# A change to a kernel

A Trainium2 kernel in raw Bass. Each change is traced through the code before it is run; then its result is given, and at the end why.

## The inputs

The reference program's inputs, by name, type and shape:

~~~text
x: float32 [32, 64, 512]
ctx_4096: float32 [32, 64, 512]
L0_xattn_wq: float32 [512, 4096]
L0_xattn_wk: float32 [512, 1024]
L0_xattn_wv: float32 [512, 1024]
L0_xattn_wo: float32 [4096, 512]
L0_ffn_W0: bfloat16 [1792, 512]
L0_ffn_bias0: bfloat16 [1792]
L0_ffn_W1: bfloat16 [512, 1792]
L0_ffn_bias1: bfloat16 [512]
L1_xattn_Wq: float32 [512, 512]
L1_xattn_Wk: float32 [512, 128]
L1_xattn_Wv: float32 [512, 128]
L1_xattn_Wo: float32 [512, 512]
L1_ffn_weight: float32 [512, 512]
L1_ffn_bias: float32 [512]
L1_ffn_centroids: float32 [64, 512]
L1_ffn_assignments: int32 [512]
~~~

## The kernel

This version passes the check below. Parts that the changes do not touch are left out, as marked.

~~~python
import math
import concourse.bass as bass
from concourse import mybir
from contextlib import ExitStack
F32 = mybir.dt.float32
F16 = mybir.dt.float16
BF16 = mybir.dt.bfloat16
U32 = mybir.dt.uint32
I32 = mybir.dt.int32
ALU = mybir.AluOpType
ACT = mybir.ActivationFunctionType
AX = mybir.AxisListType
P = 128
BATCH, SEQ, DIM = 32, 64, 512
TOKENS = BATCH * SEQ
TILES = TOKENS // P
KC = DIM // P
BLOCK = 512
BLOCKS = TOKENS // BLOCK
BT = BLOCK // P
BB = BLOCK // SEQ
GROUPS, REP = 8, 4
HEAD0 = 128
HEAD1 = 16
# ... lines 25 to 40 left out
def quant_scales(dve, amax, scale, rec, tmp, step, base, part=(0, SCALE_STEPS)):
# ... lines 42 to 45 left out
    ops = (
# ... lines 47 to 49 left out
        lambda: tt(rest, first, top, ALU.subtract),
# ... lines 51 to 53 left out
        lambda: tt(top, scale, first, ALU.subtract),
# ... lines 55 to 58 left out
        lambda: stt(top, rem, BELOW, top, ALU.is_lt, ALU.subtract),
# ... lines 60 to 63 left out
    for n in range(*part):
        if n:
            dve.wait_ge(step, base + n)
        ops[n]().then_inc(step, 1)
# ... lines 68 to 80 left out
def fused_decoder_kernel(nc, x, ctx, wq0, wk0, wv0, wo0, w0, b0, w1, b1,
                         wq1, wk1, wv1, wo1, weight, bias, centroids, assignments, out):
    stack = ExitStack()
    with stack:
        def sb(where, name, shape, dt):
            return where.enter_context(nc.sbuf_tensor(name, shape, dt))
# ... lines 87 to 119 left out
        def ln_scales(dve, use, part):
# ... lines 121 to 123 left out
            for n, op in enumerate((lambda: dve.tensor_tensor(work[:, s], guess[:, s], guess[:, s], ALU.mult),
# ... lines 125 to 132 left out
        def ln_stats_vector(dve, use, parts, loaded=None):
            for part in parts:
# ... lines 135 to 138 left out
        def ln_stats_scalar(act, use, parts):
            for part in parts:
# ... lines 141 to 162 left out
        def scales_x(dve, part):
            dve.wait_ge(xa_done, part + 1)
            s = slice(part * BT, (part + 1) * BT)
# ... lines 166 to 177 left out
        def first_x_pool(pool):
            pool.wait_ge(x_sems["xsum"], 1)
            pool.tensor_tensor(VX, VX, MX, ALU.subtract).then_inc(x_sems["xq_done"], 1)
            pool.wait_ge(x_sems["xq_done"], 1)
            pool.tensor_tensor(QX, VX, xs[:, 0, :].unsqueeze(2).to_broadcast([P, KC, P]), ALU.mult).then_inc(x_sems["xqs_done"], 1)
# ... lines 183 to 202 left out
        def load_qkv(sp, g):
            sp.dma_start(SQ[:, :, :], wq0[:, bass.ds(g * NQH, NQH)].rearrange("(c p) n -> p c n", p=P)).then_inc(W["sq_ld"], 16)
            for i, w in enumerate((wk0, wv0)):
# ... lines 206 to 214 left out
        def low_q(dve, g):
            dve.wait_ge(W["qkv_hi"], g * 2 + 1)
            dve.scalar_tensor_tensor(out=WQ[:, 1, :, :], in0=SQ[:, :, :], scalar=WEIGHT_SCALE, in1=WQ[:, 0, :, :],
                                     op0=ALU.mult, op1=ALU.subtract).then_inc(W["qkv_lo"], 1)
        def low_kv(dve, g):
            dve.wait_ge(W["qkv_hi"], g * 2 + 2)
            dve.scalar_tensor_tensor(out=WKV[:, 1, :, :, :], in0=SKV[:, :, :, :], scalar=WEIGHT_SCALE, in1=WKV[:, 0, :, :, :],
                                     op0=ALU.mult, op1=ALU.subtract).then_inc(W["qkv_lo"], 1)
# ... lines 223 to 242 left out
        def load_kv1(sp):
            for i, w in enumerate((wk1, wv1)):
                sp.dma_start(SKV1[:, :, i, :], w.rearrange("(c p) n -> p c n", p=P)).then_inc(ld1["skv_ld"], 16)
        def project_kv1(pe, bank, blk, value):
            passes = [(k, ab) for ab in PASSES for k in range(KC)]
            for i in range(BT if value else 1):
                for n, (k, (a, b)) in enumerate(passes):
# ... lines 250 to 262 left out
        def low_kv1(dve, bank, blk, value):
            to, source = kv1_views(1, bank, blk, value)
            return dve.scalar_tensor_tensor(out=to, in0=source, scalar=UNSCALE, in1=kv1_views(0, bank, blk, value)[0],
                                            op0=ALU.mult, op1=ALU.subtract)
        kv1 = (SKV1, WKV1, KT1, V1, project_kv1, high_kv1, low_kv1)
        def load_weights1(sp):
            sp.dma_start(SQ1[:, :, :], wq1.rearrange("(c p) n -> p c n", p=P)).then_inc(ld1["sq_ld"], 16)
            for g in range(GROUPS):
                sp.dma_start(SO1[g * HEAD1:(g + 1) * HEAD1, :, :],
                             wo1[g * REP * HEAD1:(g + 1) * REP * HEAD1, :].rearrange("(j d) n -> d j n", d=HEAD1)).then_inc(ld1["so_ld"], 16)
# ... lines 273 to 275 left out
        with ExitStack() as ph:
# ... lines 277 to 283 left out
            tp_done = sem(ph, "p0_tp_done")
            hi_done = sem(ph, "p0_hi_done")
            lo_done = sem(ph, "p0_lo_done")
            ended = x_ld + c_ld + [ident_ready, xn_ready, tp_done, hi_done, lo_done]
# ... lines 288 to 290 left out
            def _(sp):
                for i in range(BLOCKS):
                    rows = slice(i * BLOCK, (i + 1) * BLOCK)
# ... lines 294 to 301 left out
            def _(pool):
                pool.memset(ident[:, :], 0.0).then_inc(ident_ready, 1)
                pool.wait_ge(ident_ready, 1)
                pool.affine_select(out=ident[:, :], in_=ident[:, :], compare_op=ALU.not_equal, fill=1.0,
                                   base=0, pattern=[[-1, P]], channel_multiplier=1).then_inc(ident_ready, 1)
                for i in range(TILES):
                    pool.wait_ge(stats_ready, i // BT + 1)
                    if i >= 2:
                        pool.wait_ge(tp_done, UNITS.index((1, i - 2)) + 1)
# ... lines 311 to 313 left out
            def _(pe):
                pe.wait_ge(ident_ready, 2)
                for n, (x_too, i) in enumerate(UNITS):
# ... lines 317 to 327 left out
                    last.then_inc(tp_done, 1)
# ... lines 329 to 334 left out
            def _(act):
                for n in range(2 * TILES):
                    if n % (2 * BT) == 0:
                        ln_stats_scalar(act, 0, (n // (2 * BT),))
                    act.wait_ge(tp_done, n + 1)
# ... lines 340 to 343 left out
            def _(dve):
                for n in range(2 * TILES):
# ... lines 346 to 348 left out
                    dve.tensor_tensor(dst(n, 1), bank(n), dst(n, 0), ALU.subtract).then_inc(lo_done, 1)
# ... lines 350 to 356 left out
        WQ1 = SH[:, :].bitcast(F16).rearrange("p (s j c g d) -> p s j (c g) d", s=2, j=REP, c=KC, g=GROUPS)
# ... lines 358 to 363 left out
def attention0(nc, sb, pb, sem, X, ident, XT, CT, w0, w1, w0t_dram, w1t_dram, ahead_of_ffn0,
               weights, weight_sems, loads, splits, piece, bits16, VW, first_x, ended):
    exp_scale = float(HEAD0) ** -0.5
    with ExitStack() as ph:
# ... lines 368 to 373 left out
        KT = sb(ph, "KT", [P, 2, BB, SEQ], F16)
        V = sb(ph, "V", [P, 2, 2, BT, HEAD0], F16)
# ... lines 376 to 379 left out
        OT = sb(ph, "OT", [P, 2, REP, BLOCK], F16)
# ... lines 381 to 391 left out
        names = ("o_hi o_lo sc_done pj_done pt_done pv_done xp_done "
                 "exp_done pj_hi e_hi ot_hi max_done sub_done sum_done rcp_done p_done pj_lo e_lo ot_lo x_acc "
                 "wb_ld wb2_ld wa_done wstep ww_done wcut wbits wm_done wsum wqs_done wq_done wt_done wt_hi wt_lo w_st")
        S = {n: sem(ph, "a0_" + n) for n in names.split()} | weight_sems
# ... lines 396 to 398 left out
        def prepared(t, last):
            return [] if last else [(n, lo, hi) for n, (at, lo, hi) in enumerate(PREP) if at == t]
# ... lines 401 to 403 left out
        def _(sp):
            for done in ended:
                sp.sem_clear(done)
            for g in range(GROUPS):
                for t in range(SPG):
                    for part, split in enumerate(("e_hi", "e_lo")):
# ... lines 410 to 412 left out
                    for n, lo, hi in prepared(t - 1, g == GROUPS - 1):
                        for part, split in enumerate(("wt_hi", "wt_lo")):
# ... lines 415 to 431 left out
        def _(pool):
            with pool.Fori(0, GROUPS - 1) as g:
                for n, (t, lo, hi) in enumerate(PREP):
                    v = VW[:, n, 0:hi - lo, :]
                    pool.wait_ge(S["wsum"], g * 2 + (n + 1))
                    pool.tensor_tensor(v, v, MW[:, 0:hi - lo, :], ALU.subtract).then_inc(S["wq_done"], 1)
                    pool.wait_ge(S["wq_done"], g * 2 + (n + 1))
                    pool.tensor_tensor(v, v, ws[:, lo:hi].unsqueeze(2).to_broadcast([P, hi - lo, P]), ALU.mult).then_inc(S["wqs_done"], 1)
            first_x[2](pool)
        @block.tensor
        def _(pe):
            def project(g, t, units):
                for u in units:
# ... lines 445 to 447 left out
                    if not (isinstance(g, int) and g == 0 and t == 0 and u < 2):
                        pe.wait_ge(S["pj_lo"], n_of(g, t, 6, u - 1))
                    tokens = slice(t * BLOCK, (t + 1) * BLOCK)
                    if u < 5:
                        for n, (k, (a, b)) in enumerate([(k, ab) for ab in PASSES for k in range(KC)]):
# ... lines 453 to 455 left out
                    else:
                        for i in range(BT):
                            for n, (k, (a, b)) in enumerate([(k, ab) for ab in PASSES for k in range(KC)]):
                                own = slice(t * BLOCK + i * P, t * BLOCK + (i + 1) * P)
                                last = pe.matmul(bank[:, i * P:(i + 1) * P], CT[:, a, k, own], WKV[:, b, k, 1, :],
                                                 start=n == 0, stop=n == 3 * KC - 1)
                    last.then_inc(S["pj_done"], 1)
            def scores(g, t):
                pe.wait_ge(S["pj_lo"], n_of(g, t, 6, 5))
                for jp in range(2):
                    for b in range(BB):
                        for n, (qa, ka) in enumerate(PASSES):
                            last = pe.matmul(sc[jp][:, b * SEQ:(b + 1) * SEQ], QT[:, qa, b, 2 * jp:2 * jp + 2, :],
                                             KT[:, ka, b, :], start=n == 0, stop=n == 2)
                    last.then_inc(S["sc_done"], 1)
            def weigh_values(g, t, pair):
                if pair == 0:
                    pe.wait_ge(S["pj_lo"], n_of(g, t, 6, 6))
                    pe.wait_ge(S["pt_done"], n_of(g, t, 32, 32))
                else:
                    pe.wait_ge(S["ot_lo"], n_of(g, t, 4, 2))
                for s in range(2):
                    for n, (a, b) in enumerate(PASSES):
                        for h in range(2):
                            rows = slice(h * SEQ, (h + 1) * SEQ)
# ... lines 481 to 483 left out
            def project_out(g, t):
                pe.wait_ge(S["o_lo"], g + 1)
                for i in range(BT):
                    pe.wait_ge(S["ot_lo"], n_of(g, t, 4, 2 * (i // 2) + 2))
                    if i >= 2:
                        pe.wait_ge(S["x_acc"], n_of(g, t, 4, i - 1))
                    for n, (j, (a, b)) in enumerate([(j, ab) for j in range(REP) for ab in PASSES]):
                        last = pe.matmul(xp[i % 2][:, :], OT[:, a, j, i * P:(i + 1) * P], WO[:, b, j, :],
# ... lines 492 to 512 left out
            with pe.Fori(0, GROUPS - 1) as g:
                group(g, False)
            group(GROUPS - 1, True)
# ... lines 516 to 521 left out
        def o_out(part, pair, h):
            return OT[:, part, :, pair * 256:(pair + 1) * 256].rearrange("p j (s b t) -> p b s j t", s=2, b=2)[:, h, :, :, :]
        @block.scalar
        def _(act):
# ... lines 526 to 537 left out
            def high(g, t, units):
                for u in units:
                    act.wait_ge(S["pj_done"], n_of(g, t, 6, u + 1))
                    if u < 4:
                        act.activation(QT[:, 0, :, u, :], q_bank(u), ACT.Copy, scale=UNSCALE).then_inc(S["pj_hi"], 1)
                    elif u == 4:
                        act.activation(KT[:, 0, :, :], q_bank(u), ACT.Copy, scale=UNSCALE).then_inc(S["pj_hi"], 1)
                    else:
                        act.activation(V[:, t % 2, 0, :, :], v_bank(), ACT.Copy, scale=UNSCALE).then_inc(S["pj_hi"], 1)
            def high_out(g, t, pair):
                act.wait_ge(S["pv_done"], n_of(g, t, 2, pair + 1))
                for h in range(2):
                    act.activation(o_out(0, pair, h), o_bank(h), ACT.Copy).then_inc(S["ot_hi"], 1)
            def group(g, last):
                for t in range(SPG):
# ... lines 553 to 564 left out
                    if t == 0:
                        act.wait_ge(S["so_ld"], g * 16 + 16)
                        act.wait_ge(S["xp_done"], g * (SPG * 4) + 1)
                        act.activation(WO[:, 0, :, :], SO[:, :, :], ACT.Copy, scale=WEIGHT_SCALE).then_inc(S["o_hi"], 1)
# ... lines 569 to 590 left out
                    if t == 1 and not last:
                        act.wait_ge(S["o_lo"], g + 1)
# ... lines 593 to 595 left out
                    if t == 1 and last:
                        act.wait_ge(S["w_st"], 32 * (GROUPS - 1) + 16)
                        act.wait_ge(S["qkv_lo"], 2 * GROUPS)
                        act.wait_ge(S["o_lo"], GROUPS)
# ... lines 600 to 606 left out
            with act.Fori(0, GROUPS - 1) as g:
                group(g, False)
            group(GROUPS - 1, True)
        @block.vector
        def _(dve):
            def low(g, t, u):
                dve.wait_ge(S["pj_hi"], n_of(g, t, 6, u + 1))
                if u < 5:
                    to = (QT[:, 1, :, u, :], QT[:, 0, :, u, :]) if u < 4 else (KT[:, 1, :, :], KT[:, 0, :, :])
                    dve.scalar_tensor_tensor(out=to[0], in0=q_bank(u), scalar=UNSCALE, in1=to[1],
                                             op0=ALU.mult, op1=ALU.subtract).then_inc(S["pj_lo"], 1)
                else:
                    dve.scalar_tensor_tensor(out=V[:, t % 2, 1, :, :], in0=v_bank(), scalar=UNSCALE, in1=V[:, t % 2, 0, :, :],
                                             op0=ALU.mult, op1=ALU.subtract).then_inc(S["pj_lo"], 1)
            def low_out(g, t, pair):
                for h in range(2):
                    dve.wait_ge(S["ot_hi"], n_of(g, t, 4, 2 * pair + h + 1))
                    dve.tensor_tensor(o_out(1, pair, h), o_bank(h), o_out(0, pair, h), ALU.subtract).then_inc(S["ot_lo"], 1)
            def amax_weights(g, half):
                cs = slice(half * 8, (half + 1) * 8)
# ... lines 627 to 635 left out
            def low_weights(g, n, lo, hi):
                dve.wait_ge(S["wt_hi"], g * 2 + (n + 1))
                dve.scalar_tensor_tensor(out=WH[:, 1, :, :], in0=VW[:, n, :, :], scalar=WEIGHT_SCALE, in1=WH[:, 0, :, :],
                                         op0=ALU.mult, op1=ALU.subtract).then_inc(S["wt_lo"], 1)
            def scores_less_max(g, t, jp):
                s3 = sc[jp][:, :].rearrange("p (b k) -> p b k", b=BB)
                dve.wait_ge(S["sc_done"], n_of(g, t, 2, jp + 1))
                dve.reduce_max(ST[:, 0, jp, :], s3, AX.X).then_inc(S["max_done"], 1)
                dve.wait_ge(S["max_done"], n_of(g, t, 2, jp + 1))
                dve.tensor_tensor(E[:, jp, :, :], s3, ST[:, 0, jp, :].unsqueeze(2).to_broadcast([P, BB, SEQ]),
                                  ALU.subtract).then_inc(S["sub_done"], 1)
# ... lines 647 to 652 left out
            def normalise(g, t, jp):
                dve.wait_ge(S["rcp_done"], n_of(g, t, 2, jp + 1))
                dve.tensor_tensor(E[:, jp, :, :], E[:, jp, :, :], ST[:, 2, jp, :].unsqueeze(2).to_broadcast([P, BB, SEQ]),
                                  ALU.mult).then_inc(S["p_done"], 1)
            def low_probs(g, t, jp):
                dve.wait_ge(S["e_hi"], n_of(g, t, 2, jp + 1))
                dve.tensor_tensor(EH[:, 1, jp, :], E[:, jp, :, :].rearrange("p b k -> p (b k)"), EH[:, 0, jp, :],
                                  ALU.subtract).then_inc(S["e_lo"], 1)
# ... lines 661 to 665 left out
            def last_block(g, t):
# ... lines 667 to 679 left out
                low_out(g, t, 0)
                low_out(g, t, 1)
# ... lines 682 to 690 left out
            def group(g, last):
                for t in range(SPG):
# ... lines 693 to 711 left out
                    if t == 0:
                        dve.wait_ge(S["o_hi"], g + 1)
                        dve.scalar_tensor_tensor(out=WO[:, 1, :, :], in0=SO[:, :, :], scalar=WEIGHT_SCALE, in1=WO[:, 0, :, :],
                                                 op0=ALU.mult, op1=ALU.subtract).then_inc(S["o_lo"], 1)
# ... lines 716 to 726 left out
                    low_out(g, t, 0)
                    if more:
                        low(*nxt, 5)
                    low_out(g, t, 1)
# ... lines 731 to 750 left out
            with dve.Fori(0, GROUPS - 1) as g:
                group(g, False)
            group(GROUPS - 1, True)
def ffn0(nc, sb, pb, sem, X, ident, ahead_of_ffn0, x_scales, x_buffers, x_sems, w1t_dram, b0, b1,
         loads1, ln_stats, SH, queries1, kv1, loaded1):
    with ExitStack() as ph:
# ... lines 757 to 783 left out
        S = {n: sem(ph, "f0_" + n) for n in names.split()} | x_sems | loaded1
# ... lines 785 to 788 left out
        def query_columns(j):
            return SQ1[:, :, :].rearrange("p k (g j d) -> p j (k g) d", g=GROUPS, j=REP)[:, j, :, :]
# ... lines 791 to 800 left out
        def steps(engine, step):
            for i in range(-1, 6):
                step((0, i))
            with engine.Fori(3, TILES // 2 - 1) as p:
                step((p, 0))
                step((p, 1))
            for i in range(TILES - 2, TILES + 3):
                step((0, i))
        @block.sync
        def _(sp):
# ... lines 811 to 813 left out
            def step(i):
# ... lines 815 to 822 left out
            for i in range(TILES + 1):
# ... lines 824 to 829 left out
                step((0, i))
        @block.tensor
        def _(pe):
            def first_product(i, qs):
                for q in qs:
# ... lines 835 to 839 left out
                    for n, (k, (a, b)) in enumerate([(k, ab) for ab in PASSES for k in range(KC)]):
# ... lines 841 to 863 left out
            def step(i):
# ... lines 865 to 880 left out
            steps(pe, step)
        @block.scalar
        def _(act):
# ... lines 884 to 930 left out
            def step(i):
# ... lines 932 to 967 left out
            steps(act, step)
        @block.vector
        def _(dve):
            def quant_x(i):
# ... lines 972 to 974 left out
                dve.tensor_tensor(VX[:, :, :], VX[:, :, :], MX[:, :, :], ALU.subtract).then_inc(S["xq_done"], 1)
# ... lines 976 to 984 left out
            def grid_d(i):
                sems = [S[n] for n in ("dw_done", "dcut", "dbits", "dm_done", "dsum")]
                for n, (a, b) in enumerate(HALVES):
                    to_grid(dve, VD[:, i[1] % 2, a:b, :], MD[:, a:b, :], sems, count(i, 2, n + 1), (0, 3))
                for n, (a, b) in enumerate(HALVES):
                    to_grid(dve, VD[:, i[1] % 2, a:b, :], MD[:, a:b, :], sems, count(i, 2, n + 1), (3, 4))
            def off_grid_d(i):
                r = i[1] % 2
                for n, (a, b) in enumerate(HALVES):
                    dve.wait_ge(S["dsum"], count(i, 2, n + 1))
                    dve.tensor_tensor(VD[:, r, a:b, :], VD[:, r, a:b, :], MD[:, a:b, :], ALU.subtract).then_inc(S["dq_done"], 1)
            def low_x(i):
                dve.wait_ge(S["xt_hi"], count(i, 1, 1))
                dve.tensor_tensor(XD[:, i[1] % 2, 1, :, :], xt[:, :].rearrange("p (k t) -> p k t", k=KC), XD[:, i[1] % 2, 0, :, :],
                                  ALU.subtract).then_inc(S["xt_lo"], 1)
            def low_d(i, n):
# ... lines 1001 to 1004 left out
                dve.tensor_tensor(HL[:, 1, a:b, :], VD[:, i[1] % 2, a:b, :], HL[:, 0, a:b, :],
                                  ALU.subtract).then_inc(S["dl_done"], 1)
# ... lines 1007 to 1015 left out
            def step(i):
# ... lines 1017 to 1030 left out
                if fixed(i) == TILES - 1:
                    dve.wait_ge(S["kvw_hi"], 1)
                    dve.scalar_tensor_tensor(out=WKV1[:, 1, :, :, :], in0=SKV1[:, :, :, :], scalar=WEIGHT_SCALE, in1=WKV1[:, 0, :, :, :],
                                             op0=ALU.mult, op1=ALU.subtract).then_inc(S["kvw_lo"], 1)
# ... lines 1035 to 1043 left out
                for n, piece in enumerate(x_pieces):
                    if fixed(i) == X3_STEPS[n]:
                        piece(dve, 3)
                if fixed(i) == TILES + 1:
                    low_keys_values((2, 3))
                    for j in range(REP):
                        dve.wait_ge(S["qw_hi"], j + 1)
                        dve.scalar_tensor_tensor(out=WQ1[:, 1, j, :, :], in0=query_columns(j), scalar=WEIGHT_SCALE, in1=WQ1[:, 0, j, :, :],
                                                 op0=ALU.mult, op1=ALU.subtract)
                for part in LN_STEPS.get(fixed(i), ()):
                    dve.wait_ge(S["x_done"], (part + 1) * BT)
                    stats_vector(dve, 2, (part,))
            steps(dve, step)
        @block.gpsimd
        def _(pool):
            def dequantise_x(i):
                if live(ahead(i, -1)):
                    pool.wait_ge(S["xt_done"], count(i, 1, 0))
                pool.wait_ge(S["xq_done"], count(i, 1, 1))
                pool.tensor_tensor(QX[:, :, :], VX[:, :, :], xs[:, nr(i), :].unsqueeze(2).to_broadcast([P, KC, P]),
                                   ALU.mult).then_inc(S["xqs_done"], 1)
            def add_x(i):
                pool.wait_ge(S["eb_done"], count(i, 1, 1))
                pool.tensor_tensor(X[:, nr(i), :], X[:, nr(i), :], EB[:, i[1] % 2, :], ALU.add).then_inc(S["x_done"], 1)
            def step(i):
                older, after = (ahead(i, by) for by in (-3, 2))
                if live(after):
                    dequantise_x(after)
                if live(older):
                    add_x(older)
            for zeros in (B0S, B1S):
                pool.memset(zeros[:, :], 0.0).then_inc(S["bias_zeroed"], 1)
            pool.memset(ones[:, :], 0.0).then_inc(S["ones_done"], 1)
            pool.wait_ge(S["ones_done"], 1)
            pool.memset(ones[0:1, :], 1.0).then_inc(S["ones_done"], 1)
            steps(pool, step)
def attention1(nc, sb, pb, sem, X, ident, CT, rstd, nmr, ln, SO, loaded, load_weights2, WQ, kv1, VW, piece, bits16):
    exp_scale = float(HEAD1) ** -0.5
    with ExitStack() as ph:
        _, _, KT, V, project_kv1, high_kv1, low_kv1 = kv1
# ... lines 1084 to 1090 stand in the diff
        RC = sb(ph, "RC1", [P, 2, 4, GROUPS], F32)
        RX = sb(ph, "RX1", [P, 4, GROUPS, HEAD1], F32)
        RS = sb(ph, "RS1", [P, DIM], F32)
        ON = sb(ph, "ON1", [P, DIM], F32)
        OT = sb(ph, "OT1", [P, 2, 2, REP, P], F16)
        XN = VW[:, 0, :, :].rearrange("p (t c) k -> p t (c k)", t=2)
        XO = VW[:, 1, :, :].rearrange("p (r c) n -> p r (c n)", r=2)
        words = bits16(CT)
        E, at = piece(words, 0, (4, GROUPS, SEQ), F32)
        EH, at = piece(words, at, (2, 4, GROUPS * SEQ), F16)
        PT = []
        for _ in range(2):
            buffer, at = piece(words, at, (2, 4, 4, P), F16)
# ... lines 1104 to 1110 stand in the diff
        stats_vector, stats_scalar, stats_ready, parts_before = ln
        block = ph.enter_context(nc.Block())
        AHEAD = 2 * BT
        UNITS = BLOCKS * REP
        def tp_bank(n):
            return (rt, ob)[n % 2] if n < AHEAD else rt
        def pj_bank(m):
# ... lines 1118 to 1123 stand in the diff
                        sp.wait_ge(S[split], 4 * t + 2 * b + 2)
                        if t >= 2:
# ... lines 1126 to 1131 stand in the diff
        @block.gpsimd
        def _(pool):
            def normal(n):
                pool.wait_ge(stats_ready, parts_before(2) + n // BT + 1)
                if n >= 2:
# ... lines 1137 to 1173 stand in the diff
                if t >= 2:
                    add_x(t - 2)
                if t + AHEAD < TILES:
                    normal(t + AHEAD)
# ... lines 1178 to 1190 stand in the diff
                pe.wait_ge(S["xn_done"], n + 1)
                if n >= AHEAD:
                    pe.wait_ge(S["r_out"], n - AHEAD)
                    pe.wait_ge(S["tp_lo"], n)
                elif n >= 2:
                    pe.wait_ge(S["tp_lo"], n - 1)
                for k in range(KC):
                    last = pe.transpose(tp_bank(n)[:, k * P:(k + 1) * P], XN[:, n % 2, k * P:(k + 1) * P], ident[:, :])
                last.then_inc(S["tp_done"], 1)
            def project(m):
                blk, u = m // REP, m % REP
                if u == 0:
                    pe.wait_ge(S["tp_lo"], blk * BT + BT)
                if m >= REP:
                    pe.wait_ge(S["pj_lo"], m)
                elif m >= 2:
                    pe.wait_ge(S["pj_lo"], m - 1)
                for n, (k, (a, b)) in enumerate([(k, ab) for ab in PASSES for k in range(KC)]):
                    w = WQ[:, a, u, k * GROUPS:(k + 1) * GROUPS, :].rearrange("p g d -> p (g d)")
                    last = pe.matmul(pj_bank(m)[:, :], w, XT[blk % 2][:, b, k, :], start=n == 0, stop=n == 3 * KC - 1)
                last.then_inc(S["pj_done"], 1)
# ... lines 1212 to 1218 stand in the diff
                    else:
                        pe.wait_ge(S["sub_done"], 4 * (t - 1) + u + 1)
                    for n, (qa, ka) in enumerate(PASSES):
                        last = pe.matmul(sc[u][:, :], QT[t // BT % 2][:, qa, 2 * (t % BT) + b, 2 * jp:2 * jp + 2, :],
                                         KM[:, t % 2, ka, :, b, :], start=n == 0, stop=n == 2)
                    last.then_inc(S["sc_done"], 1)
            def spread(t):
                pe.wait_ge(S["rx_done"], t + 1)
                pe.wait_ge(S["tp_lo"], min(t + AHEAD + 1, TILES))
                pe.wait_ge(S["r_out"], t)
                for u in range(4):
                    last = pe.transpose(rt[:, u * P:(u + 1) * P], RX[:, u, :, :].rearrange("p g d -> p (g d)"), ident[:, :])
                last.then_inc(S["r_done"], 1)
            def weigh_values(t, b):
                if b == 0:
                    pe.wait_ge(S["vm_done"], t + 1)
                    pe.wait_ge(S["on_done"], t)
                    if t == 0:
                        pe.wait_ge(S["tp_lo"], AHEAD)
                pe.wait_ge(S[f"pt{b}_done"], 32 * t + 32)
                for n, (va, pa) in enumerate(PASSES):
                    for gp in range(4):
                        last = pe.matmul(ob[gp * 32:(gp + 1) * 32, b * 256:(b + 1) * 256], VM[:, t % 2, va, b, gp, :],
                                         PT[t % 2][:, pa, 2 * b:2 * b + 2, gp, :], start=n == 0, stop=n == 2)
                last.then_inc(S["ot_done"], 1)
            def project_out(t):
                pe.wait_ge(S["ot_lo"], t + 1)
                pe.wait_ge(S["xp_out"], t)
                if t == 0:
                    pe.wait_ge(S["pj_lo"], REP)
                for n, (j, (a, b)) in enumerate([(j, ab) for j in range(REP) for ab in PASSES]):
                    last = pe.matmul(xp[:, :], OT[:, t % 2, a, j, :], WO[:, b, j, :], start=n == 0, stop=n == 3 * REP - 1)
                last.then_inc(S["xp_done"], 1)
            for unit in range(4):
                project_kv1(pe, sc[unit], 2 + unit // 2, unit % 2).then_inc(S["kv_done"], 1)
                if unit == 1:
                    for n in range(BT):
                        transposes(n)
            for m in range(REP):
                project(m)
            for n in range(BT, AHEAD):
                transposes(n)
            for t in range(TILES + 1):
                if t < TILES:
                    scores(t, (0, 1))
                if t >= 1:
                    weigh_values(t - 1, 0)
                if t < TILES:
                    scores(t, (2, 3))
                if t >= 1:
                    spread(t - 1)
                    weigh_values(t - 1, 1)
                if t + REP < UNITS:
                    project(t + REP)
                if t + AHEAD < TILES:
                    transposes(t + AHEAD)
                if t >= 1:
                    project_out(t - 1)
        @block.scalar
        def _(act):
            def high_x(n):
                act.wait_ge(S["tp_done"], n + 1)
                act.activation(XT[n // BT % 2][:, 0, :, n % BT * P:(n % BT + 1) * P],
                               tp_bank(n)[:, :].rearrange("p (k t) -> p k t", k=KC), ACT.Copy).then_inc(S["tp_hi"], 1)
            def high(m):
                act.wait_ge(S["pj_done"], m + 1)
                act.activation(QT[m // REP % 2][:, 0, :, m % REP, :], pj_bank(m)[:, :].rearrange("p (b t) -> p b t", b=BB),
                               ACT.Copy, scale=UNSCALE).then_inc(S["pj_hi"], 1)
            def high_keys_values(units):
                for unit in units:
                    act.wait_ge(S["kv_done"], 4 + unit + 1)
# ... lines 1290 to 1296 stand in the diff
                    act.wait_ge(S["kv_lo"], 4)
                for b in range(2):
                    for h in range(2):
                        src = V[b * 64:(b + 1) * 64, :, t, :].rearrange("p s (q h d) -> p s q h d", q=4, h=2)[:, :, :, h, :]
                        to = VM[h * 64:(h + 1) * 64, t % 2, :, b, :, h * HEAD1:(h + 1) * HEAD1]
                        last = act.activation(to, src, ACT.Copy)
                last.then_inc(S["vm_done"], 1)
            def exp(t, u):
                act.wait_ge(S["sub_done"], 4 * t + u + 1)
                act.activation(E[:, u, :, :], E[:, u, :, :], ACT.Exp, scale=exp_scale).then_inc(S["exp_done"], 1)
            def high_probs(t, u):
                act.wait_ge(S["exp_done"], 4 * t + u + 1)
                if t >= 1:
                    act.wait_ge(S[f"pt{u // 2}_done"], 32 * t)
                act.activation(EH[:, 0, u, :], E[:, u, :, :].rearrange("p g k -> p (g k)"), ACT.Copy).then_inc(S["e_hi"], 1)
            def widen(t):
                act.wait_ge(S["rcp_done"], 2 * t + 2)
                act.wait_ge(S["r_done"], t)
                act.activation(RX[:, :, :, :].rearrange("p u g d -> p (u g) d"),
                               RC[:, t % 2, :, :].rearrange("p u g -> p (u g)").unsqueeze(2).to_broadcast([P, 4 * GROUPS, HEAD1]),
                               ACT.Copy).then_inc(S["rx_done"], 1)
            def spread_out(t):
                act.wait_ge(S["r_done"], t + 1)
                act.wait_ge(S["on_done"], t)
                act.activation(RS[:, :], rt[:, :], ACT.Copy).then_inc(S["r_out"], 1)
            def high_out(t):
                act.wait_ge(S["on_done"], t + 1)
                if t >= 2:
                    act.wait_ge(S["xp_done"], t - 1)
                act.activation(OT[:, t % 2, 0, :, :].rearrange("p j (b t) -> p b j t", b=2),
                               ON[:, :].rearrange("p (b j t) -> p b j t", b=2, j=REP), ACT.Copy).then_inc(S["ot_hi"], 1)
            def out_x(t):
                act.wait_ge(S["xp_done"], t + 1)
                if t >= 2:
                    act.wait_ge(S["x_acc"], t - 1)
                act.activation(XO[:, t % 2, :], xp[:, :], ACT.Copy, scale=UNSCALE).then_inc(S["xp_out"], 1)
            high_keys_values((0, 1))
            for n in range(BT):
                high_x(n)
            high_keys_values((2, 3))
            stats_scalar(act, 2, (BLOCKS - 1,))
            act.wait_ge(S["so_ld"], 16 * GROUPS)
            act.activation(WO[:, 0, :, :], SO[:, :, :], ACT.Copy, scale=WEIGHT_SCALE).then_inc(S["o_hi"], 1)
# ... lines 1340 to 1342 left out
            for n in range(BT, AHEAD):
                high_x(n)
            for t in range(TILES + 1):
# ... lines 1346 to 1366 left out
                if t + AHEAD < TILES:
                    high_x(t + AHEAD)
# ... lines 1369 to 1372 left out
        def _(dve):
            def low_x(n):
                dve.wait_ge(S["tp_hi"], n + 1)
                own = slice(n % BT * P, (n % BT + 1) * P)
                dve.tensor_tensor(XT[n // BT % 2][:, 1, :, own], tp_bank(n)[:, :].rearrange("p (k t) -> p k t", k=KC),
                                  XT[n // BT % 2][:, 0, :, own], ALU.subtract).then_inc(S["tp_lo"], 1)
            def low(m):
                dve.wait_ge(S["pj_hi"], m + 1)
                to = QT[m // REP % 2]
                dve.scalar_tensor_tensor(out=to[:, 1, :, m % REP, :], in0=pj_bank(m)[:, :].rearrange("p (b t) -> p b t", b=BB),
                                         scalar=UNSCALE, in1=to[:, 0, :, m % REP, :],
                                         op0=ALU.mult, op1=ALU.subtract).then_inc(S["pj_lo"], 1)
            def low_keys_values(units):
                for unit in units:
                    dve.wait_ge(S["kv_hi"], 4 + unit + 1)
                    low_kv1(dve, sc[unit], 2 + unit // 2, unit % 2).then_inc(S["kv_lo"], 1)
            def scores_less_max(t, us):
                s3 = [sc[u][:, :].rearrange("p (g k) -> p g k", g=GROUPS) for u in range(4)]
                for u in us:
                    dve.wait_ge(S["sc_done"], 4 * t + u + 1)
                    dve.reduce_max(ST[:, 0, u, :], s3[u], AX.X).then_inc(S["max_done"], 1)
                for u in us:
                    dve.wait_ge(S["max_done"], 4 * t + u + 1)
                    if t >= 1:
                        dve.wait_ge(S["e_lo"], 4 * (t - 1) + u + 1)
                    dve.tensor_tensor(E[:, u, :, :], s3[u], ST[:, 0, u, :].unsqueeze(2).to_broadcast([P, GROUPS, SEQ]),
                                      ALU.subtract).then_inc(S["sub_done"], 1)
            def sums(t, b):
                us = slice(2 * b, 2 * b + 2)
                dve.wait_ge(S["exp_done"], 4 * t + 2 * b + 2)
                dve.reduce_sum(ST[:, 1, us, :], E[:, us, :, :], AX.X).then_inc(S["sum_done"], 1)
                dve.wait_ge(S["sum_done"], 2 * t + b + 1)
                if t >= 2:
                    dve.wait_ge(S["rx_done"], t - 1)
                dve.reciprocal(RC[:, t % 2, us, :], ST[:, 1, us, :]).then_inc(S["rcp_done"], 1)
            def normalise(t):
                dve.wait_ge(S["ot_done"], 2 * t + 2)
                dve.wait_ge(S["r_out"], t + 1)
# ... lines 1411 to 1421 stand in the diff
            low_keys_values((2, 3))
            stats_vector(dve, 2, (BLOCKS - 1,))
            dve.wait_ge(S["o_hi"], 1)
            dve.scalar_tensor_tensor(out=WO[:, 1, :, :], in0=SO[:, :, :], scalar=WEIGHT_SCALE, in1=WO[:, 0, :, :],
                                     op0=ALU.mult, op1=ALU.subtract).then_inc(S["o_lo"], 1)
            for m in range(REP):
                low(m)
            for n in range(BT, AHEAD):
                low_x(n)
            for t in range(TILES + 1):
                if t < TILES:
                    scores_less_max(t, (0, 1))
                    scores_less_max(t, (2, 3))
                if t >= 1:
# ... lines 1436 to 1443 stand in the diff
                    sums(t, 1)
                if t + AHEAD < TILES:
                    low_x(t + AHEAD)
def ffn1(nc, sb, pb, sem, X, ident, rstd, nmr, ln, staged, loaded, out):
    AHEAD = 2
    STORE = 2
    with ExitStack() as ph:
        SW, SC, BI, AS = staged
        WT = sb(ph, "WT", [P, 2, KC, DIM], F16)
        CTT = sb(ph, "CTT", [P, 2, KC, CLUSTERS], F16)
        OH = sb(ph, "OH", [CLUSTERS, DIM], F16)
        cid = sb(ph, "cid", [CLUSTERS, 1], F32)
        cidi = sb(ph, "cidi", [CLUSTERS, 1], I32)
        ones = sb(ph, "ones", [P, P], F16)
        XN = sb(ph, "XN2", [P, 2, DIM], F32)
        XT = sb(ph, "XT2", [P, 2, 2, KC, P], F16)
        DN = sb(ph, "DN", [P, TILES, DIM], F32)
        EX = sb(ph, "EX", [P, 2, CLUSTERS], F32)
        cs = sb(ph, "cs", [P, 2, 4], F32)
        HT = sb(ph, "HT", [P, 2, CLUSTERS], F32)
        HA = sb(ph, "HA", [P, CLUSTERS], F16)
        QS = sb(ph, "QS", [P, TILES], F32)
        CSEL = sb(ph, "CSEL", [CLUSTERS, P], F16)
        RSEL = sb(ph, "RSEL", [P, DIM], F32)
        BS = sb(ph, "BS", [P, DIM], F16)
        BH = sb(ph, "BH", [P, 3, DIM], F16)
        BR = sb(ph, "BR", [P, DIM], F32)
        rows = sb(ph, "bias_rows", [P, P], F16)
        tp = [pb(ph, f"t2_{i}") for i in range(2)]
        dn = [pb(ph, f"dn{i}") for i in range(2)]
        lg = [pb(ph, f"lg{i}") for i in range(2)]
        rs = [pb(ph, f"rs{i}") for i in range(2)]
        names = ("cid_done oh_done xn_done tp_done tp_hi tp_lo dn_done lg_done dn_out "
                 "max_done nmax_done exp_done limit_done hit_done any_done qs_done count_done csel_done  x_done stored bias_zeroed bias_step bias_ready")
        S = {n: sem(ph, "f1_" + n) for n in names.split()} | loaded
        moments, scales, stats_scalar, stats_ready, parts_before = ln
        block = ph.enter_context(nc.Block())
        HALF = TILES // 2
        FIRST = 5
# ... lines 1483 to 1501 left out
        def _(pool):
# ... lines 1503 to 1510 left out
            pool.iota(cidi[:, :], pattern=[[0, 1]], base=0, channel_multiplier=1).then_inc(S["cid_done"], 1)
            pool.wait_ge(S["cid_done"], 1)
            pool.tensor_copy(cid[:, :], cidi[:, :]).then_inc(S["cid_done"], 1)
            for t in range(TILES):
                pool.wait_ge(stats_ready, parts_before(3) + t // 2 + 1)
                if t >= 2:
                    pool.wait_ge(S["tp_done"], FIRST + t - 1)
                pool.tensor_scalar(XN[:, t % 2, :], X[:, t, :], rstd[:, t:t + 1], nmr[:, t:t + 1],
                                   ALU.mult, ALU.add).then_inc(S["xn_done"], 1)
        @block.tensor
        def _(pe):
            pe.wait_ge(S["w_ld"], 16)
            for u in range(4):
                if u >= 2:
                    pe.wait_ge(S["tp_lo"], u - 1)
                for k in range(KC):
                    last = pe.transpose(tp[u % 2][:, k * P:(k + 1) * P], SW[:, u, k * P:(k + 1) * P], ident[:, :])
                last.then_inc(S["tp_done"], 1)
            pe.wait_ge(S["c_ld"], 16)
            pe.wait_ge(S["tp_lo"], 3)
# ... lines 1531 to 1533 left out
            last.then_inc(S["tp_done"], 1)
            def transposes(p, r):
                pe.wait_ge(S["xn_done"], p * 2 + (r + 1))
                pe.wait_ge(S["tp_lo"], p * 2 + (FIRST + r - 1))
                for k in range(KC):
                    last = pe.transpose(tp[(FIRST + r) % 2][:, k * P:(k + 1) * P], XN[:, r, k * P:(k + 1) * P], ident[:, :])
                last.then_inc(S["tp_done"], 1)
            def products(p, r):
                pe.wait_ge(S["tp_lo"], p * 2 + (FIRST + r + 1))
# ... lines 1543 to 1545 left out
                for n, (k, (a, b)) in enumerate([(k, ab) for k in range(KC) for ab in PASSES]):
# ... lines 1547 to 1552 left out
                for n, (k, (a, b)) in enumerate([(k, ab) for k in range(KC) for ab in PASSES]):
# ... lines 1554 to 1574 left out
        def _(act):
            for u in range(FIRST):
                act.wait_ge(S["tp_done"], u + 1)
                act.activation(w_out(0, u), w_bank(u), ACT.Copy, scale=WEIGHT_SCALE).then_inc(S["tp_hi"], 1)
# ... lines 1579 to 1581 left out
            def high(p, r):
                act.wait_ge(S["tp_done"], p * 2 + (FIRST + r + 1))
                act.activation(XT[:, r, 0, :, :], x_bank(r), ACT.Copy).then_inc(S["tp_hi"], 1)
# ... lines 1585 to 1591 left out
            def step(p):
# ... lines 1593 to 1596 left out
                if live(p + AHEAD):
                    stats_scalar(act, 3, (p + AHEAD,))
            stats_scalar(act, 3, (AHEAD,))
            with act.Fori(1, HALF - AHEAD) as p:
                step(p)
            for p in range(HALF - AHEAD, HALF):
                step(p)
            exps(HALF - 1, 1)
        @block.vector
        def _(dve):
            moments(dve, 3, 0)
            for u in range(FIRST):
                dve.wait_ge(S["tp_hi"], u + 1)
                dve.scalar_tensor_tensor(out=w_out(1, u), in0=w_bank(u), scalar=WEIGHT_SCALE, in1=w_out(0, u),
                                         op0=ALU.mult, op1=ALU.subtract).then_inc(S["tp_lo"], 1)
# ... lines 1612 to 1620 left out
            for n in range(3):
                dve.wait_ge(S["bias_step"], 2 * n + 1)
                dve.tensor_copy(BH[:, n, :], BR[:, :]).then_inc(S["bias_step"], 1)
                if n < 2:
                    dve.wait_ge(S["bias_step"], 2 * n + 2)
                    dve.tensor_tensor(BR[:, :], BR[:, :], BH[:, n, :], ALU.subtract).then_inc(S["bias_step"], 1)
            dve.wait_ge(S["bias_step"], 6)
            dve.wait_ge(S["bias_zeroed"], 4)
            for n in range(3):
                row = slice(32 * n, 32 * n + 1)
                dve.tensor_copy(BS[row, :], BH[row, n, :]).then_inc(S["bias_ready"], 1)
            dve.tensor_scalar(OH[:, :], AS[:, :], cid[:, 0:1], None, ALU.is_equal).then_inc(S["oh_done"], 1)
            def low(p, r):
                dve.wait_ge(S["tp_hi"], p * 2 + (FIRST + r + 1))
                dve.tensor_tensor(XT[:, r, 1, :, :], x_bank(r), XT[:, r, 0, :, :], ALU.subtract).then_inc(S["tp_lo"], 1)
# ... lines 1636 to 1656 left out
            def step(p):
# ... lines 1658 to 1661 left out
                if live(p + AHEAD):
                    moments(dve, 3, p + AHEAD)
# ... lines 1664 to 1667 left out
                if live(p + AHEAD):
                    scales(dve, 3, p + AHEAD)
            low(0, 0)
            low(0, 1)
            moments(dve, 3, AHEAD)
            maxima(0, 0)
            scales(dve, 3, AHEAD)
            for p in range(1, HALF):
                step(p)
# ... lines 1677 to 1688 left out
            for n in range(TILES // STORE):
                tiles = slice(n * STORE, (n + 1) * STORE)
                dve.copy_predicated(X[:, tiles, :], RSEL[:, :].bitcast(U32).unsqueeze(1).to_broadcast([P, STORE, DIM]),
# ... lines 1692 to 1713 left out
~~~

## The check

Each version is built for the chip and then run in the instruction-level simulator with its race detector on. The run must end, and the outputs must be finite and agree with the reference within bounds. A version can fail by a data race, a semaphore race, a deadlock, NaN or inf, wrong values, a read of memory that it has not written, or a refusal by the build. The simulator fills memory that was never written with NaN and refuses most reads of bytes that still belong to an earlier tile.

## Change 1, to the kernel above

~~~diff
--- before.py
+++ after.py
@@ -1084,7 +1084,6 @@
         QT = [sb(ph, f"QT1_{i}", [P, 2, BB, REP, SEQ], F16) for i in range(2)]
         XT = [sb(ph, f"XT1_{i}", [P, 2, KC, BLOCK], F16) for i in range(2)]
         WO = sb(ph, "WO1", [P, 2, REP, DIM], F16)
-        mask = sb(ph, "mask", [P, GROUPS], F16)
         KM = sb(ph, "KM", [P, 2, 2, GROUPS, 2, SEQ], F16)
         VM = sb(ph, "VM", [P, 2, 2, 2, 4, 2 * HEAD1], F16)
         ST = sb(ph, "ST1", [P, 2, 4, GROUPS], F32)
@@ -1104,7 +1103,7 @@
             PT.append(buffer)
         sc = [pb(ph, f"sc1_{i}") for i in range(4)]
         ob, rt, pj, xp = (pb(ph, n) for n in ("ob1", "rt1", "n1_pj", "a1_xp"))
-        names = ("mask_done o_hi o_lo xn_done tp_done tp_hi tp_lo pj_done pj_hi pj_lo kv_lo km_done vm_done "
+        names = ("zeroed o_hi o_lo xn_done tp_done tp_hi tp_lo pj_done pj_hi pj_lo kv_lo km0_done km1_done vm_done "
                  "sc_done max_done sub_done exp_done sum_done rcp_done e_hi e_lo pt0_done pt1_done "
                  "rx_done r_done r_out ot_done on_done ot_hi ot_lo xp_done xp_out x_acc")
         S = {n: sem(ph, "a1_" + n) for n in names.split()} | loaded
@@ -1118,6 +1117,19 @@
             return (pj, xp)[m % 2] if m < REP else pj
         @block.sync
         def _(sp):
+            def block_keys(t):
+                if t == 0:
+                    sp.wait_ge(S["zeroed"], 1)
+                if t >= 2:
+                    sp.wait_ge(S["sc_done"], 4 * (t - 1))
+                if t == AHEAD:
+                    sp.wait_ge(S["kv_lo"], 4)
+                for g in range(GROUPS):
+                    own = slice(g * HEAD1, (g + 1) * HEAD1)
+                    sp.dma_start(KM[own, t % 2, :, g, :, :].rearrange("p s b k -> p s (b k)"),
+                                 KT[own, :, t * P:(t + 1) * P]).then_inc(S[f"km{t % 2}_done"], 16)
+            block_keys(0)
+            block_keys(1)
             for t in range(TILES):
                 for b in range(2):
                     for part, split in enumerate(("e_hi", "e_lo")):
@@ -1126,6 +1138,8 @@
                             sp.wait_ge(S["ot_done"], 2 * (t - 2) + b + 1)
                         sp.dma_start_transpose(PT[t % 2][:, part, 2 * b:2 * b + 2, :, :].rearrange("p u q n -> p (u q) n"),
                                                EH[:, part, 2 * b:2 * b + 2, :].rearrange("p u n -> p (u n)")).then_inc(S[f"pt{b}_done"], 16)
+                    if b == 0 and t + 2 < TILES:
+                        block_keys(t + 2)
                 if t == 1:
                     sp.wait_ge(S["o_lo"], 1)
                     load_weights2(sp)
@@ -1137,37 +1151,26 @@
                     pool.wait_ge(S["tp_done"], n - 1)
                 pool.tensor_scalar(XN[:, n % 2, :], X[:, n, :], rstd[:, n:n + 1], nmr[:, n:n + 1],
                                    ALU.mult, ALU.add).then_inc(S["xn_done"], 1)
-            def block_keys(t, parts):
-                if t >= 2:
-                    pool.wait_ge(S["sc_done"], 4 * (t - 1))
-                if t == AHEAD:
-                    pool.wait_ge(S["kv_lo"], 4)
-                for s in parts:
-                    pool.tensor_tensor(KM[:, t % 2, s, :, :, :].rearrange("p g b k -> p g (b k)"),
-                                       KT[:, s, t * P:(t + 1) * P].unsqueeze(1).to_broadcast([P, GROUPS, P]),
-                                       mask[:, :].unsqueeze(2).to_broadcast([P, GROUPS, P]), ALU.mult).then_inc(S["km_done"], 1)
             def low_probs(t, u):
                 pool.wait_ge(S["e_hi"], 4 * t + u + 1)
                 if t >= 1:
                     pool.wait_ge(S[f"pt{u // 2}_done"], 32 * t)
                 pool.tensor_tensor(EH[:, 1, u, :], E[:, u, :, :].rearrange("p g k -> p (g k)"), EH[:, 0, u, :],
                                    ALU.subtract).then_inc(S["e_lo"], 1)
+            def low_out(t):
+                pool.wait_ge(S["ot_hi"], t + 1)
+                pool.tensor_tensor(OT[:, t % 2, 1, :, :].rearrange("p j (b t) -> p b j t", b=2),
+                                  ON[:, :].rearrange("p (b j t) -> p b j t", b=2, j=REP),
+                                  OT[:, t % 2, 0, :, :].rearrange("p j (b t) -> p b j t", b=2), ALU.subtract).then_inc(S["ot_lo"], 1)
             def add_x(t):
                 pool.wait_ge(S["xp_out"], t + 1)
                 pool.tensor_tensor(X[:, t, :], X[:, t, :], XO[:, t % 2, :], ALU.add).then_inc(S["x_acc"], 1)
             normal(0)
             normal(1)
-            pool.memset(mask[:, :], 1.0).then_inc(S["mask_done"], 1)
-            for n, (step, base, cm) in enumerate(((-HEAD1, 0, 1), (HEAD1, HEAD1 - 1, -1))):
-                pool.wait_ge(S["mask_done"], n + 1)
-                pool.affine_select(out=mask[:, :], in_=mask[:, :], compare_op=ALU.is_ge, fill=0.0, base=base,
-                                   pattern=[[step, GROUPS]], channel_multiplier=cm).then_inc(S["mask_done"], 1)
+            pool.memset(KM[:, :, :, :, :, :], 0.0).then_inc(S["zeroed"], 1)
             normal(2)
             normal(3)
-            pool.memset(VM[:, :, :, :, :, :], 0.0).then_inc(S["mask_done"], 1)
-            pool.wait_ge(S["mask_done"], 3)
-            for t in range(2):
-                block_keys(t, range(2))
+            pool.memset(VM[:, :, :, :, :, :], 0.0).then_inc(S["zeroed"], 1)
             for n in range(4, AHEAD):
                 normal(n)
             for t in range(TILES + 2):
@@ -1178,13 +1181,11 @@
                 if t < TILES:
                     low_probs(t, 0)
                     low_probs(t, 1)
-                if t + 2 < TILES:
-                    block_keys(t + 2, (0,))
+                if 1 <= t <= TILES:
+                    low_out(t - 1)
                 if t < TILES:
                     low_probs(t, 2)
                     low_probs(t, 3)
-                if t + 2 < TILES:
-                    block_keys(t + 2, (1,))
         @block.tensor
         def _(pe):
             def transposes(n):
@@ -1212,7 +1213,7 @@
             def scores(t, us):
                 for u in us:
                     b, jp = u // 2, u % 2
-                    pe.wait_ge(S["km_done"], 2 * t + 2)
+                    pe.wait_ge(S[f"km{t % 2}_done"], 16 * GROUPS * (t // 2 + 1))
                     pe.wait_ge(S["pj_lo"], REP * (t // BT) + REP)
                     if t == 0:
                         pe.wait_ge(S["kv_lo"], u + 1)
@@ -1290,7 +1291,7 @@
                     high_kv1(act, sc[unit], 2 + unit // 2, unit % 2).then_inc(S["kv_hi"], 1)
             def place_values(t):
                 if t == 0:
-                    act.wait_ge(S["mask_done"], 4)
+                    act.wait_ge(S["zeroed"], 2)
                 if t >= 2:
                     act.wait_ge(S["ot_done"], 2 * (t - 1))
                 if t == AHEAD:
@@ -1411,11 +1412,6 @@
                 if t >= 1:
                     dve.wait_ge(S["ot_lo"], t)
                 dve.tensor_tensor(ON[:, :], ob[:, :], RS[:, :], ALU.mult).then_inc(S["on_done"], 1)
-            def low_out(t):
-                dve.wait_ge(S["ot_hi"], t + 1)
-                dve.tensor_tensor(OT[:, t % 2, 1, :, :].rearrange("p j (b t) -> p b j t", b=2),
-                                  ON[:, :].rearrange("p (b j t) -> p b j t", b=2, j=REP),
-                                  OT[:, t % 2, 0, :, :].rearrange("p j (b t) -> p b j t", b=2), ALU.subtract).then_inc(S["ot_lo"], 1)
             low_keys_values((0, 1))
             for n in range(BT):
                 low_x(n)
@@ -1436,8 +1432,6 @@
                     normalise(t - 1)
                 if t < TILES:
                     sums(t, 0)
-                if t >= 1:
-                    low_out(t - 1)
                 if t + REP < UNITS:
                     low(t + REP)
                 if t < TILES:
~~~

### Trace

1. The hunks in order.
   - Buffers: the `mask` tile goes.
   - Names: `mask_done` and `km_done` go; `zeroed`, `km0_done` and `km1_done` arrive.
   - SP gains `block_keys(t)`: eight DMAs from `KT` into the diagonal blocks of `KM[:, t % 2]`, +16 each on `km{t%2}_done`. Calls for 0 and 1 come first, then t+2 after the b=0 transposes of each t.
   - Pool loses its `block_keys` and the mask building. It gains a memset of `KM` and `low_out`, called for t-1 between the two pairs of `low_probs`.
   - PE `scores` waits on `km{t%2}_done`.
   - ACT `place_values` waits for `zeroed` at 2.
   - DVE loses `low_out` and its call.

2. Does the DMA form build the same `KM`? The old mask kept p-16g >= 0 and 16g+15-p >= 0, so partition p kept group p//16. The new `own = slice(g * HEAD1, (g + 1) * HEAD1)` writes exactly partitions 16g..16g+15 of group g. Destination `KM[own, t % 2, :, g, :, :]` is 16 x 2 x 2 x 64, seen as 16 x 2 x 128; source `KT[own, :, t*P:(t+1)*P]` is 16 x 2 x 128. The old code indexed `KT[:, s, t * P:(t + 1) * P]`, so the axes match. Both sides step partitions only in dim 0, as the Trainium skill's DMA page demands. `KM` is F16 and the old multiply needed no scale. `KT`'s declaration is left out, but it is a matmul-split destination; nothing printed suggests another dtype. Values agree.

3. Who writes the off-diagonal bytes? `pool.memset(KM[...], 0.0)` covers both slots, all 4096 elements per partition, and later DMAs touch only the diagonal, so zeros survive reuse. SP waits `zeroed` >= 1 before the first DMA. PE reads after km0_done or km1_done, which follow SP's wait, so the zeros are ordered too. Tile 1's DMAs stand behind the same wait in SP's program. The memset has the rank of the existing `VM` memset.

4. Can the `zeroed` waits be met by the wrong increment? `KM`'s memset gives 1 and `VM`'s gives 2, both on Pool. The skill calls the Pool queue strict FIFO, and `xn_done` is counted the same way across engines. ACT's value 2 requires both memsets; the old value 4 was three mask steps plus `VM`. Closed.

5. Counts on the km semaphores. One tile adds 8 x 16 = 128. PE waits `16 * GROUPS * (t // 2 + 1)`: t=0 waits km0 at 128, t=1 km1 at 128, t=8 km0 at 640, t=15 km1 at 1024. Tiles 0,2,...,14 give km0 eight rounds, 1024. Could tile t+2's increments fill tile t's count early? They are issued only after `sc_done` >= 4*(t+1), which requires all four `scores(t, u)`, each past its km wait. All eight DMAs of one tile share a semaphore, but the wait is for the full sum, so the skill's warning about partial counts is met.

6. Reuse of `KM` slots: `block_keys(t)` waits `sc_done` >= 4*(t-1). At t=2 that is 4, all of `scores(0)`; at t=15 it is 56, through `scores(13)`, the last reader of slot 1. PE matmuls complete in order. Closed.

7. `KT` sources. Tiles 0..7 come from blocks 0 and 1, finished in the preceding Block; the units here write blocks 2 and 3, columns from 1024. SP reads those columns first at `block_keys(8)`, issued at t=6, after `kv_lo` >= 4. Tiles 9..15 follow on SP. The DMA therefore never meets the DVE or ACT writes of `KT`.

8. Does the new SP wait block something it needs? At SP trip t, after b=0, SP waits for `scores(t,(2,3))`. PE needs before that: `weigh_values(t-1,0)`, hence pt0_done 32t, from SP trip t-1; `km` of t, issued in trip t-2; and `sub_done` of t-1. Nothing comes from SP trip t, b=1. For t=0 the scores need km0 at 128, `pj_lo` 4 and `kv_lo`, none from later SP work. For t=13, sc_done 56 has the same shape. The last call is 15, at t=13. The b=1 transposes need `e_hi` of u=3, which needs those scores anyway.

9. Legality of Pool `low_out`: `ON` F32 and `OT` F16 are both SBUF tiles, so no PSUM operand reaches GpSimd. The shapes are P x 2 x 4 x 64, unchanged from DVE. Producer and consumer across engines: Pool waits `ot_hi` t+1 (ACT wrote `OT` part 0 after `on_done` t+1, so `ON` is complete). Next overwrite of `ON`: `normalise(t)` still has `dve.wait_ge(S["ot_lo"], t)`, a real cross-engine wait now. ACT's read of `ON` is covered through `ot_hi`. `OT` slot reuse: `high_out(t)` waits `xp_done` t-1, so `project_out(t-2)` has finished, and Pool inherits it.

10. Does Pool's order make a cycle? Trip t: `low_probs(t,0..1)`, then `low_out(t-1)` waiting ot_hi t, then `low_probs(t,2..3)`. ot_hi t needs on_done t, which needs ot_done 2t and r_out t; PE gets there after `scores(t,(2,3))` and `pt1_done` 32t, from SP trip t-1. DVE reaches `normalise(t-1)` after `scores_less_max(t,(2,3))`, which needs `e_lo` of tile t-1 only. None needs `low_probs(t,2)`. At t=1 `low_out(0)` needs ot_done 2; at t=8 ot_done 16; at t=16 `low_out(15)` runs with no `low_probs`, and `1 <= t <= TILES` covers 0..15. `add_x(t-2)` at the head needs ot_lo t-1, made in trip t-1; t=17 finishes `add_x(15)`.

11. One new dependence through Pool's queue: `low_out(t-1)`, which makes ot_lo t, now stands there behind `low_probs(t,1)` and so `high_probs(t,1)` on ACT, where in DVE's queue it stood behind `sums(t,0)` and so `exp(t,1)`. A cycle would arise, for one, if ACT ran `out_x(t-1)` ahead of `high_probs(t,1)`. ACT's loop lines 1346 to 1366 are left out, so this remains open, with no printed line showing it.

12. Waits removed with the old blocks. DVE loses its wait on `ot_hi`; its following writes include `RC` (waits `rx_done`), `QT` low half (waits `pj_hi`) and `XT` (waits `tp_hi`). Pool loses `sc_done` and `kv_lo`; `XN` has `tp_done`, `EH` part 1 has pt, `X` has `xp_out`. Each carries its own wait. No printed reader of `mask`, `mask_done` or `km_done` remains. Space shrinks by the mask; semaphores grow by one.

13. Weighing: block contents, counts, slot reuse and both queue orders close. The riskiest new access is the DMA into `KM[own, t % 2]`, closed by `sp.wait_ge(S["sc_done"], 4 * (t - 1))` and the initial `zeroed` wait. The remaining doubt is the unprinted ACT order. The forecast is a pass.

Verdict before the run: it passes the check (chance of passing: 85 in 100).

### Result

The version passed the check. It also gave the right result on a Trainium2 chip.

## Why change 1 passed

A near version failed with a semaphore race:

~~~text
SemaphoreRace: PE (I-8192) waits for semaphore $217 a1_km_done >= 128, which can be met by SP (I-7335) (incremented it to 16), SP (I-7336) (incremented it to 32), SP (I-7337) (incremented it to 48), SP (I-7338) (incremented it to 64), SP (I-7339) (incremented it to 80), SP (I-7340) (incremented it to 96), SP (I-7341) (incremented it to 112), SP (I-7342) (incremented it to 128) and also by SP (I-7343) (incremented it to 144), SP (I-7344) (incremented it to 160), SP (I-7345) (incremented it to 176), SP (I-7346) (incremented it to 192), SP (I-7347) (incremented it to 208), SP (I-7348) (incremented it to 224), SP (I-7349) (incremented it to 240), SP (I-7350) (incremented it to 256): on hardware  [cut]
~~~

From that version to this one:

~~~diff
--- before.py
+++ after.py
@@ -1104,5 +1104,5 @@
         sc = [pb(ph, f"sc1_{i}") for i in range(4)]
         ob, rt, pj, xp = (pb(ph, n) for n in ("ob1", "rt1", "n1_pj", "a1_xp"))
-        names = ("zeroed o_hi o_lo xn_done tp_done tp_hi tp_lo pj_done pj_hi pj_lo kv_lo km_done vm_done "
+        names = ("zeroed o_hi o_lo xn_done tp_done tp_hi tp_lo pj_done pj_hi pj_lo kv_lo km0_done km1_done vm_done "
                  "sc_done max_done sub_done exp_done sum_done rcp_done e_hi e_lo pt0_done pt1_done "
                  "rx_done r_done r_out ot_done on_done ot_hi ot_lo xp_done xp_out x_acc")
@@ -1128,5 +1128,5 @@
                     own = slice(g * HEAD1, (g + 1) * HEAD1)
                     sp.dma_start(KM[own, t % 2, :, g, :, :].rearrange("p s b k -> p s (b k)"),
-                                 KT[own, :, t * P:(t + 1) * P]).then_inc(S["km_done"], 16)
+                                 KT[own, :, t * P:(t + 1) * P]).then_inc(S[f"km{t % 2}_done"], 16)
             block_keys(0)
             block_keys(1)
@@ -1182,5 +1182,5 @@
                     low_probs(t, 0)
                     low_probs(t, 1)
-                if t >= 1:
+                if 1 <= t <= TILES:
                     low_out(t - 1)
                 if t < TILES:
@@ -1214,5 +1214,5 @@
                 for u in us:
                     b, jp = u // 2, u % 2
-                    pe.wait_ge(S["km_done"], 16 * GROUPS * (t + 1))
+                    pe.wait_ge(S[f"km{t % 2}_done"], 16 * GROUPS * (t // 2 + 1))
                     pe.wait_ge(S["pj_lo"], REP * (t // BT) + REP)
                     if t == 0:
~~~

The fault that the message reports is in the completion count of the key DMAs. `block_keys(0)` and `block_keys(1)` are issued back to back, so sixteen DMAs can be in flight together. The near version put all of them on one `km_done` and waited for `16 * GROUPS * (t + 1)`, which is 128 for tile 0. Its message lists I-7335 to I-7342 (16 to 128) and also I-7343 to I-7350 (144 to 256). By the issue order, these are likely tile 0's eight and tile 1's eight. Tile 1's early increments could fill tile 0's count while a tile 0 block had not landed.

The passing version increments `S[f"km{t % 2}_done"]`, and PE waits for `16 * GROUPS * (t // 2 + 1)`. Tile 0 alone feeds `km0_done` up to 128, and tile 1 alone feeds `km1_done`. The next user of a semaphore is tile t+2. Its DMAs stand behind `sp.wait_ge(S["sc_done"], 4 * (t - 1))`, which becomes 4*(t+1) for that tile and so follows every score of tile t. That same line guards the reuse of the `KM` slot. The diff also bounds Pool's `low_out` with `1 <= t <= TILES`, a separate repair that the message does not report: with `if t >= 1:` the trip t=17 would call `low_out(16)` and wait for `ot_hi` at 17, while DVE's 16 `normalise` calls bring `on_done` only to 16 and so allow only 16 `high_out` calls.

The deciding rule comes from the message. The Trainium skill's DMA page supports it: engines finish independently, and two DMAs in flight on one semaphore can fill each other's count.

The trace in hindsight. Step 5 decided it: 128 per tile, waits of 128, 128, 640 and 1024 at t=0, 1, 8 and 15, and tile t+2 held until `sc_done` reaches 4*(t+1). It asked only about t+2; tile t+1, the near version's fault, is excluded by the parity name it had counted. Steps 6 and 7 recount correctly: 56 at t=15, and columns from 1024 at tile 8. Step 11 left the ACT order open on left-out lines, and step 2 left the dtype of `KT` open; the simulator pass and the right result on the chip settle both for this version.

To carry over. When loads move to DMAs that count on a semaphore, check whether the next tile's DMAs can be in flight with neither the wait for the current tile's full count nor the increments that it counts ordered before them. If they can, one cure is to give each slot in flight its own semaphore, with its reuse ordered behind the consumer, as here.
